# A change to a kernel

A Trainium2 kernel in Tile for eight cores. Each change is traced through the code before it is run; then its result is given, and at the end why.

## The inputs

From the reference program:

~~~python
kernel_name = 'mk_hybrid_d1_jaxref_r8_d2a28d'
~~~

The reference program's inputs, by name, type and shape, before any split over the cores:

~~~text
L0_attn_a_x: bfloat16 [32, 256, 128]
L0_attn_a_W_qkv: bfloat16 [384, 128]
L0_attn_a_b_qkv: bfloat16 [384]
L0_attn_a_W_out: bfloat16 [128, 128]
L0_attn_a_b_out: bfloat16 [128]
L0_attn_b_Wq: bfloat16 [128, 128]
L0_attn_b_Wk: bfloat16 [128, 128]
L0_attn_b_Wv: bfloat16 [128, 128]
L0_attn_b_Wp: bfloat16 [128, 128]
L0_attn_b_pos_emb_k: bfloat16 [256, 8]
L0_ffn_gate_w: bfloat16 [32, 128]
L0_ffn_gate_bias: bfloat16 [32]
L0_ffn_w_gate: bfloat16 [32, 64, 128]
L0_ffn_w_up: bfloat16 [32, 64, 128]
L0_ffn_w_down: bfloat16 [32, 128, 64]
L0_ffn_sh_gate: bfloat16 [128, 128]
L0_ffn_sh_up: bfloat16 [128, 128]
L0_ffn_sh_down: bfloat16 [128, 128]
~~~

## The kernel

This version passes the check below. Parts that the changes do not touch are left out, as marked.

~~~python
from contextlib import contextmanager
import numpy as np
import concourse.bass as bass
from concourse import mybir
F32 = mybir.dt.float32
BF = mybir.dt.bfloat16
F16 = mybir.dt.float16
ALU = mybir.AluOpType
AF = mybir.ActivationFunctionType
AX = mybir.AxisListType
PSUM = bass.MemoryType.PSUM
NB = 4
NT = 8
TOPK = 76
N_COUNT = 5
Z0 = 0.575
BRK = 0.4
# ... lines 18 to 24 stand in the diff
def input_shard_spec():
    return {"L0_attn_a_x": (("core_a", "core_b", "hbm"), None, None)}
class Net:
    def __init__(self, tc, ins, pools):
        self.tc, self.nc, self.ins = tc, tc.nc, {k: v[tuple(slice(None) for _ in v.shape)] for k, v in ins.items()}
        self.cst, self.big, self.wk, self.sm, self.ps = pools
# ... lines 31 to 33 left out
    def bank(self):
        return self.pu.tile([128, 512], F32, name="bank", tag="bank", bufs=6)
    @contextmanager
    def units(self):
        with self.tc.tile_pool(name="tmp", bufs=1) as self.tmp, self.tc.tile_pool(name="psu", bufs=1, space=PSUM) as self.pu:
            yield
    def misc(self, dt=F32, cols=512):
        return self.ps.tile([128, cols], dt, name="misc", tag="misc", bufs=2)
    def ev(self, out, in_, eng=None):
        if eng is None:
            self.flip ^= 1
            eng = "a" if self.flip else "v"
        if eng == "a":
            self.nc.scalar.copy(out, in_)
        else:
            self.nc.vector.tensor_copy(out, in_)
    def const(self, arr, name, dt):
        t = self.cst.tile(list(arr.shape), dt, name=name)
# ... lines 52 to 54 left out
    def load(self, ap, shape, name, dt=BF):
        t = self.cst.tile(shape, dt, name=name)
        self.nc.sync.dma_start(out=t[:], in_=ap)
        return t
    def tpose(self, dst, blocks, eng=None, dt=BF):
# ... lines 60 to 68 left out
    def setup(self):
        nc, ins = self.nc, self.ins
        self.xb = self.load(ins["L0_attn_a_x"].rearrange("b (p s) d -> p b (s d)", p=128), [128, NB, 256], "xb")
        self.mhalf = self.cst.tile([128, 8], F32, name="mhalf")
        nc.vector.memset(self.mhalf[:], -0.5)
        self.identf = self.const(np.eye(128), "identf", F32)
# ... lines 75 to 77 left out
        brow = self.load(ins["L0_attn_a_b_qkv"].unsqueeze(0), [1, 384], "brow")
# ... lines 79 to 82 left out
        self.h0 = self.ln()
# ... lines 84 to 91 left out
        self.gsel = self.const(gsel, "gsel", BF)
# ... lines 93 to 95 left out
        wT = self.cst.tile([128, 4, 128], BF, name="wT")
        self.tpose(wT[:].rearrange("p c o -> p (c o)"), [wq[:, 0, :], wq[:, 1, :], wq[:, 2, :], wo[:]])
        self.wvT, self.woT = wT[:, 2, :], wT[:, 3, :]
        self.wqP = self.cst.tile([128, 4, 4, 32], BF, name="wqP")
        self.wkP = self.cst.tile([128, 4, 4, 32], BF, name="wkP")
        self.bqP = self.cst.tile([1, 4, 4, 32], BF, name="bqP")
        for t in (self.wkP, self.wqP, self.bqP):
            nc.gpsimd.memset(t[:], 0.0)
        for i in range(3):
            e = slice(8 * i + 8, 8 * i + 16)
            nc.vector.tensor_copy(self.wkP[:, :, :, e], wT[:, 1, :].rearrange("p (b g d) -> p b g d", g=4, d=8))
            nc.vector.tensor_copy(self.wqP[:, :, :, e], wT[:, 0, :].rearrange("p (b g d) -> p b g d", g=4, d=8))
            nc.vector.tensor_copy(self.bqP[:, :, :, e], brow[:, 0:128].rearrange("p (b g d) -> p b g d", g=4, d=8))
        self.ones = self.cst.tile([128, 512], BF, name="ones")
        nc.gpsimd.memset(self.ones[:], 1.0)
        self.bvrow = brow[:, 256:384]
# ... lines 112 to 114 left out
        pb = self.misc()
        for hb in range(4):
            nc.tensor.matmul(
                pb[:, hb : hb + 1], lhsT=self.bqP[:, hb].rearrange("p g d -> p (g d)"), rhs=self.ones[0:1, 0:1],
                start=(hb == 0), stop=(hb == 3), skip_group_check=True,
            )
        self.qbias = self.cst.tile([128, 4], F32, name="qbias")
# ... lines 122 to 127 stand in the diff
        nc.gpsimd.memset(self.hund[:], 100.0)
        self.ej = self.cst.tile([128, 8, 32], BF, name="ej")
# ... lines 130 to 137 stand in the diff
        nc.gpsimd.memset(self.ones32[:], 0.0)
        for i in range(4):
            nc.gpsimd.memset(self.ones32[:, i, 8 * i : 8 * i + 8], 1.0)
        self.woP = self.padded_out(self.wo, "woP")
    def padded_out(self, w, name):
        nc = self.nc
        wp = self.cst.tile([128, 4, 4, 8], BF, name=name + "p")
        nc.vector.tensor_copy(wp[:], w[:].rearrange("p (b g d) -> p g b d", g=4, d=8))
        o = self.cst.tile([128, 128], F32, name=name)
        self.tpose(o, [wp[:].rearrange("p g b d -> p (g b d)")])
        return o
    def setup_ffn(self):
        nc, ins = self.nc, self.ins
        wd = self.big.tile([128, 32, 64], BF, name="wld", tag="wld", bufs=1)
        nc.sync.dma_start(out=wd[:], in_=ins["L0_ffn_w_down"].rearrange("e h i -> h e i"))
        gw = self.load(ins["L0_ffn_gate_w"], [32, 128], "gw")
        gb = self.load(ins["L0_ffn_gate_bias"].unsqueeze(0), [1, 32], "gb")
        self.gT = self.cst.tile([128, 17, 128], BF, name="gT")
        self.uT = self.cst.tile([128, 17, 128], BF, name="uT")
        self.dT = self.cst.tile([128, 17, 128], BF, name="dT")
        tr = nc.sync.dma_start_transpose
        for t, w, sh in ((self.gT, "gate", "gate"), (self.uT, "up", "up")):
            tr(out=t[:, 0:16, :].rearrange("p c o -> p (c o)").unsqueeze(1), in_=ins["L0_ffn_w_" + w].rearrange("e i h -> (e i) h"))
            tr(out=t[:, 16:17, :], in_=ins["L0_ffn_sh_" + sh])
        tr(out=self.dT[:, 0:16, :], in_=wd[:].rearrange("p e i -> p (e i)"))
        tr(out=self.dT[:, 16:17, :], in_=ins["L0_ffn_sh_down"])
        p = self.misc(BF, 1024)
        nc.tensor.transpose(p[:, 0:32], gw[:], self.ident[0:32, 0:32])
        self.gwT = self.cst.tile([128, 32], F32, name="gwT")
        nc.vector.tensor_copy(self.gwT[:], p[:, 0:32])
        pb = self.misc()
        nc.tensor.matmul(pb[:, 0:32], lhsT=self.ones[0:1, 0:128], rhs=gb[:], start=True, stop=True)
        self.gbias = self.cst.tile([128, 32], F32, name="gbias")
# ... lines 171 to 179 left out
    def setup_b(self):
        nc, ins = self.nc, self.ins
# ... lines 182 to 212 left out
    def ln(self):
        nc = self.nc
        h = self.wk.tile([128, NT, 128], F32, name="h", tag="h", bufs=1)
        st = self.sm.tile([128, NT, 6], F32, name="st", tag="st")
        mv = self.sm.tile([128, NT, 2], F32, name="mv", tag="mv")
        rs = self.sm.tile([128, NT, 1], F32, name="rs", tag="rs")
        for half in range(2):
            r = range(half * 4, half * 4 + 4)
            for t in r:
                nc.vector.bn_stats(st[:, t, :], self.x[:, t, :])
                nc.vector.bn_aggr(mv[:, t, :], st[:, t, :])
            s = slice(half * 4, half * 4 + 4)
            nc.gpsimd.tensor_scalar(rs[:, s, :], mv[:, s, 1:2], 1e-5, None, op0=ALU.add)
            nc.gpsimd.tensor_tensor(rs[:, s, :], rs[:, s, :], self.mhalf[:, 0:4].unsqueeze(2), op=ALU.pow)
            for t in r:
                nc.vector.tensor_scalar(
                    h[:, t, :], self.x[:, t, :], mv[:, t, 0:1], rs[:, t, :], op0=ALU.subtract, op1=ALU.mult
                )
        return h
# ... lines 232 to 249 left out
    def qk_rows(self, wP, hh, hlo, c, bias, name):
# ... lines 251 to 254 left out
        for hb in range(4):
            u = self.unit()
            for w, first in ((hh, True), (hlo, False)):
                for n in range(2):
                    cs = slice(n * 512, n * 512 + 512)
                    nc.tensor.matmul(u[:, cs], lhsT=wP[:, hb, :], rhs=w[:, cs], start=first, stop=not first)
            r1 = self.tmp.tile([128, 1024], F16, name="r1", tag="r1", bufs=2)
            nc.scalar.activation(r1[:], u[:], AF.Identity, scale=c, bias=bc[:, hb : hb + 1])
            v4 = lambda t: t[:].rearrange("p (b s) -> p b s", b=NB)
            nc.vector.scalar_tensor_tensor(o[:, :, hb, :], v4(u), bias[:, hb : hb + 1], v4(r1), op0=ALU.add, op1=ALU.subtract)
        return o
    def v_rows(self, hT, hlo, wvT, brow):
        nc = self.nc
        v = self.v32
        for half in range(2):
            p = self.misc()
            for i in range(4):
# ... lines 272 to 274 left out
                nc.tensor.matmul(o, lhsT=hlo[:, t * 128 : t * 128 + 128], rhs=wvT, start=False, stop=(i == 3 and brow is None))
                if brow is not None:
                    nc.tensor.matmul(o, lhsT=self.ones[0:1, 0:128], rhs=brow, start=False, stop=(i == 3))
# ... lines 278 to 283 left out
    def av(self, o, b, hb, c0, n, src, first):
        nc = self.nc
        for tt in range(2):
            for k in range(2):
                for g in range(4):
                    nc.tensor.matmul(
                        o[32 * g : 32 * g + 32, k * 256 + c0 : k * 256 + c0 + n],
                        lhsT=self.ones32[:, hb, :] if k else self.v32[:, 2 * b + tt, hb * 4 + g, :],
# ... lines 292 to 303 stand in the diff
    def attn_proj(self, on, b, wP, brow):
        nc = self.nc
        po = self.misc()
        for s in range(2):
            p = po[:, s * 128 : s * 128 + 128]
            nc.tensor.matmul(p, lhsT=on[:, s:256:2], rhs=wP[:], start=(s == 0), stop=(s == 1 and brow is None), skip_group_check=True)
            if brow is not None:
                nc.tensor.matmul(p, lhsT=self.ones[0:1, 0:128], rhs=brow, start=False, stop=(s == 1), skip_group_check=True)
        xs = self.x[:, 2 * b : 2 * b + 2, :].rearrange("p t d -> p (t d)")
        nc.vector.tensor_tensor(xs, xs, po[:, 0:256], op=ALU.add)
# ... lines 314 to 326 stand in the diff
        wkf = self.wkP[:].rearrange("p b g d -> p (b g d)")
        hcr = self.tmp.tile([128, 1024], F16, name="hcr", tag="hcr", bufs=1)
        self.tpose(hcr, [hc[:, t * 128 : t * 128 + 128] for t in range(NT)], dt=F16)
        pc = self.misc()
        for b in range(NB):
# ... lines 332 to 334 left out
        cov = self.tmp.tile([128, 4, 128], BF, name="cov", tag="cov", bufs=1)
        nc.scalar.activation(cov[:].rearrange("p b d -> p (b d)"), pc[:], AF.Copy, scale=1.0 / 256.0)
        q = self.qk_rows(self.wqP[:].rearrange("p b g d -> p b (g d)"), hT, hTl, self.cq, self.qbias[:], "qP")
        cms = []
        for b in range(NB):
            u = self.unit()
            nc.tensor.matmul(u[:, 0:512], lhsT=cov[:, b, :], rhs=wkf, start=True, stop=True)
            g1 = self.tmp.tile([128, 512], BF, name="g1", tag="g1", bufs=2)
            self.ev(g1[:], u[:, 0:512])
            for hb in range(4):
                nc.tensor.matmul(
                    u[:, 512 + hb * 128 : 640 + hb * 128], lhsT=g1[:, hb * 128 : hb * 128 + 128], rhs=wk[:, hb, :],
                    start=(hb == 0), stop=(hb == 3),
                )
            cm = self.tmp.tile([128, 4, 128], BF, name="cm", tag="cm", bufs=4)
            nc.vector.tensor_tensor(
                cm[:], u[:, 512:1024].rearrange("p (b d) -> p b d", b=4),
                self.blkmask[:].unsqueeze(1).to_broadcast([128, 4, 128]), op=ALU.mult,
            )
            cms.append(cm)
        pv = [self.misc(), self.misc()]
        for b in range(NB):
# ... lines 357 to 362 left out
            z = self.tmp.tile([128, 4, 256], BF, name="z", tag="z", bufs=2)
            nc.vector.tensor_tensor(
                z[:], y[:].rearrange("p (b s) -> p b s", b=4), q[:, b], op=ALU.mult
            )
            for s in range(2):
                for hb in range(4):
                    j = (b % 2) * 4 + hb
                    nc.tensor.matmul(
                        pv[b // 2][:, 0:64].rearrange("p (t g j) -> p t g j", t=2, g=4)[:, s, :, j],
# ... lines 372 to 380 stand in the diff
        return [(b, hb, gp) for b in (2 * hf, 2 * hf + 1) for hb in range(4) for gp in range(2)]
# ... lines 382 to 387 stand in the diff
        for s in range(2):
            nc.tensor.transpose(p[:, s * 128 : s * 128 + 128], d["ts"][:, s].rearrange("p g j -> p (g j)"), self.ident16[:])
        T = self.wk.tile([128, 256], F16, name="T", tag="T%d" % hf, bufs=2)
        nc.vector.tensor_copy(T[:], p[:, 0:256])
        for g in range(4):
            for part in range(parts):
                r = 32 * g + 8 * part
                (nc.gpsimd if g % 2 else nc.sync).dma_start(
                    out=q[32 * g + part : 32 * g + part + 1, 2 * hf : 2 * hf + 2].rearrange("p b h s -> p (b h) s"),
                    in_=T[r : r + 8, :],
                )
    def set_T(self, d, src):
        nc = self.nc
        nc.vector.tensor_copy(d["ts"][:, :, :, 0:8], self.tv(src))
        nc.vector.tensor_copy(self.tv(d["tc"][:, 0, :]), d["ts"][:, :, :, 0:8])
    def emit_uT(self, q, k, b, hb, gs, us):
        for tt in range(2):
            for g, u in zip(gs, us):
                r = slice(32 * g, 32 * g + 32)
                self.nc.tensor.matmul(
                    u[:, tt * 256 : tt * 256 + 256], lhsT=k[r, b, hb, tt * 128 : tt * 128 + 128], rhs=q[r, b, hb, :],
                    start=(tt == 0), stop=(tt == 1), tile_position=(32 * g, 0),
                )
    def uT2(self, q, k, b, hb, gp):
        u = self.unit()
        self.emit_uT(q, k, b, hb, (2 * gp, 2 * gp + 1), (u[:, 0:512], u[:, 512:1024]))
        return u
    def mask(self, m, u, act, tie=True):
        nc = self.nc
        if act:
            nc.scalar.activation(m, u, AF.Sigmoid, scale=1e30, bias=self.hund[:] if tie else 0.0)
        else:
            nc.vector.tensor_scalar(m, u, 0.0, None, op0=ALU.is_ge)
    def cnt(self, pc, b, hb, ms, first, last):
        j = (b % 2) * 4 + hb
        for tt in range(2):
# ... lines 424 to 428 left out
    def cnt_copy(self, pc):
        nc = self.nc
        c16 = self.sm.tile([128, 256], F16, name="c16", tag="c16", bufs=2)
        nc.vector.tensor_copy(c16[:], pc[:, 0:256])
        return c16
    def cnt_T(self, c16):
        nc = self.nc
        p = self.misc(F16, 1024)
# ... lines 437 to 439 left out
    def update(self, d, pc):
# ... lines 441 to 443 left out
        V.tensor_scalar(tc[:, 1, :].rearrange("p (q r) -> p q r", r=8), pc, 0.0, None, op0=ALU.add)
        yield
        V.tensor_scalar(tc[:, 2, :], tc[:, 1, :], -0.5, None, op0=ALU.add)
# ... lines 447 to 449 left out
        V.tensor_scalar(d["w2"][:, 0, :], tc[:, 1, :], 76.25, None, op0=ALU.is_le)
# ... lines 451 to 455 left out
        V.tensor_tensor(df[:], lo[:], hi[:], op=ALU.subtract)
        yield
        V.scalar_tensor_tensor(a, lo[:, 1, :], -72.25, df[:, 0, :], op0=ALU.add, op1=ALU.mult)
        V.reciprocal(df[:, 1, :], df[:, 1, :])
        yield
        V.tensor_tensor(a, a, df[:, 1, :], op=ALU.mult)
        yield
        V.tensor_tensor(a, lo[:, 0, :], a, op=ALU.subtract)
        yield
        V.tensor_copy(d["ts"][:, :, :, 0:8], self.tv(a))
# ... lines 466 to 472 stand in the diff
            d = {"hf": hf}
            for nm, n in (("tc", 3), ("lo", 2), ("hi", 2), ("df", 2), ("sd", 1), ("a", 1), ("b", 1)):
                d[nm] = self.sm.tile([128, n, 64], F32, name=nm + str(hf), tag=nm + str(hf), bufs=1)
            for nm in ("w1", "w2"):
                d[nm] = self.sm.tile([128, 1, 64], mybir.dt.int16, name=nm + str(hf), tag=nm + str(hf), bufs=1)
            d["ts"] = self.wk.tile([128, 2, 4, 32], F16, name="tsrc", tag="tsrc%d" % hf, bufs=1)
            nc.gpsimd.memset(d["ts"][:], 0.0)
# ... lines 480 to 485 stand in the diff
            nc.vector.memset(d["lo"][:, 1, :], 72.5 + 256 * 0.341 * BRK)
# ... lines 487 to 493 stand in the diff
            todo = []
            n = 0
            def flush():
                nonlocal todo
                for f in [f for t, f in todo if t <= n]:
                    f()
                todo = [x for x in todo if x[0] > n]
            for it in range(N_COUNT - 1):
                for hf in range(2):
                    box = {"m": {}}
                    for i in range(8):
                        b, hb = 2 * hf + i // 4, i % 4
                        us = [self.bank() for _ in range(4)]
                        self.emit_uT(q, k, b, hb, range(4), us)
                        for g in range(4):
                            m = self.tmp.tile([128, 2, 256], BF, name="m", tag="m", bufs=16)
                            self.mask(m[:].rearrange("p t s -> p (t s)"), us[g][:], g in (0, 2) or (g == 3 and i % 2), False)
                            box["m"][i, g] = m
                        n += 1
                        def cn(i=i, b=b, hb=hb, box=box):
                            if i == 0:
                                box["pc"] = self.misc()
                            self.cnt(box["pc"], b, hb, lambda g, tt: box["m"][i, g][:, tt, :], i == 0, i == 7)
                        todo.append((n + 1, cn))
# ... lines 518 to 520 left out
                    def cT(box=box, d=st[hf]):
                        box["up"] = self.update(d, self.cnt_T(box["c16"]))
                    def up(box=box):
                        for _ in range(4):
                            next(box["up"], None)
                    todo.append((n + 1, cC))
                    todo.append((n + 2, cT))
                    for t in range(3):
                        todo.append((n + 2 + t, up))
# ... lines 530 to 539 left out
    def attn_a_window(self, q, k, st):
# ... lines 541 to 566 left out
        with self.tc.manual_schedule(engines={PEE, ACTE, DVEE}):
            pcs = []
            for hf in range(2):
# ... lines 570 to 572 left out
                us = self.a_units(hf)
                for i in range(len(us) + 1):
                    ms = []
                    if i < len(us):
# ... lines 577 to 579 left out
                        for u in uu:
                            m = self.tmp.tile([128, 2, 256], BF, name="m", tag="m", bufs=16)
                            self.mask(m[:].rearrange("p t s -> p (t s)"), u[:], True)
                            ms.append(m)
                    self.keep_warm(pc, 12 if hf == 0 and i == 0 else 1, i == 0)
                    if prev:
                        (pb, phb, pgp), pms = prev
                        allm.append(pms)
                        window(pb, phb, pgp, pms)
                        if pgp == 1:
                            self.cnt(pc, pb, phb, lambda g, tt: allm[i - 2 + g // 2][g % 2][:, tt, :], i == 2, i == len(us))
                    if i < len(us):
                        prev = us[i], ms
                    if hf == 1 and i == 1:
                        c0 = self.cnt_copy(pcs[0])
                    if hf == 1 and i == 2:
                        c0 = self.cnt_T(c0)
                    if hf == 1 and i == 4:
                        self.finish(st[0], c0)
                    if hf == 1 and i == 8:
                        self.emit_T(q, st[0], 2)
                pcs.append(pc)
        return pcs
    def finish(self, d, pc):
# ... lines 604 to 606 left out
        a, bb, sd = (d[n][:, 0, :] for n in ("a", "b", "sd"))
        nc.vector.tensor_copy(c.rearrange("p (q r) -> p q r", r=8), pc)
        nc.vector.tensor_scalar(a, c, -1.0, float(TOPK), op0=ALU.mult, op1=ALU.add)
        eq = self.big.tile([128, 64, 8], F32, name="eq", tag="eq", bufs=1)
        nc.vector.tensor_tensor(
            eq[:], a.unsqueeze(2).to_broadcast([128, 64, 8]), self.iota8[:].unsqueeze(1).to_broadcast([128, 64, 8]), op=ALU.is_equal
        )
        Vf = self.Vs[d["hf"]][:].rearrange("p s g j e -> p (s g j) e")
        nc.vector.scalar_tensor_tensor(eq[:], Vf, -1e30, eq[:], op0=ALU.max, op1=ALU.mult)
        nc.vector.tensor_reduce(bb, eq[:], axis=AX.X, op=ALU.add)
        nc.vector.tensor_scalar(a, a, 0.5, -1e-6, op0=ALU.is_ge, op1=ALU.mult)
# ... lines 618 to 627 stand in the diff
            b, hb, _ = self.a_units(hf)[2 * n]
# ... lines 629 to 637 stand in the diff
                )
                pts.append(pt)
            return b, hb, pts
        def avs(b, hb, pts):
            if hb == 0:
                ons[b] = self.misc()
            self.av(ons[b], b, hb, 0, 256, lambda g, tt: pts[g][:, tt, :], hb == 0)
        with self.tc.manual_schedule(engines={PEE, ACTE, DVEE}):
            pend, out, onn = [], None, None
            for step in range(20):
                if step < 16:
                    pend.append(scores(step // 8, step % 8))
                if step >= 2 and pend:
                    cur = pend.pop(0)
                    avs(*cur)
                else:
                    cur = None
                if onn is not None:
# ... lines 656 to 677 stand in the diff
        u = self.unit()
        hl = hT[:].rearrange("p (n l) -> p l n", l=16)
        for hh in range(16):
            for i in range(4):
                for c in range(4):
                    nc.tensor.matmul(
                        u[32 * c : 32 * c + 32, hh * 64 : hh * 64 + 64], lhsT=self.wz[:, hh, 24 - 8 * i : 56 - 8 * i], rhs=hl[:, 4 * c + i, :],
                        start=(hh % 8 == 0 and i == 0), stop=(hh % 8 == 7 and i == 3), skip_group_check=True, tile_position=(0, 32 * c),
                    )
        qs = self.big.tile([128, 1024], F16, name="qs", tag="qs", bufs=1)
        self.ev(qs[:], u[:])
        BS = self.BS
        for l in range(16):
            (nc.sync if l % 2 else nc.gpsimd).dma_start(out=BS[8 * l : 8 * l + 8, l, :], in_=qs[8 * l : 8 * l + 8, :])
        q = self.qk_rows(self.wqPb[:].rearrange("p b g d -> p b (g d)"), hT, hTl, self.cq, self.zbias, "qP")
# ... lines 693 to 703 stand in the diff
                        o = u[:, gl * 512 : gl * 512 + 512].rearrange("p (h s) -> p h s", h=4)
                        for sb in range(8):
                            w0 = 128 * tt - 16 * (8 * s + sb) + 240
                            nc.tensor.matmul(
                                o[:, :, 16 * sb : 16 * sb + 16], lhsT=self.apos[:, w0 : w0 + 128], rhs=bs[:, 2 * gp + gl, :, :, b * 16 + 8 * s + sb],
                                start=(sb == 0), stop=False, skip_group_check=True,
                            )
                    for hb in range(4):
                        for gl in range(2):
                            g = 2 * gp + gl
                            r = slice(32 * g, 32 * g + 32)
                            nc.tensor.matmul(
                                u[:, gl * 512 + hb * 128 : gl * 512 + hb * 128 + 128], lhsT=k[r, b, hb, tt * 128 : tt * 128 + 128], rhs=q[r, b, hb, s * 128 : s * 128 + 128],
# ... lines 717 to 725 stand in the diff
                ons[b] = self.misc()
            for hb in range(4):
                self.av(ons[b], b, hb, s * 128, 128, lambda g, tt: pts[tt, g // 2][:, g % 2, hb, :], s == 0 and hb == 0)
            if s == 1:
# ... lines 730 to 741 stand in the diff
        hT = self.wk.tile([128, 1024], F16, name="hT", tag="hT0", bufs=1)
        hlo = self.wk.tile([128, 1024], F16, name="hT", tag="hT1", bufs=1)
        hs = (hT, hlo) if hp else (hT,)
        DT = F32 if hp else F16
        u = self.unit()
        for t in range(NT):
            nc.tensor.transpose(u[:, t * 128 : t * 128 + 128], h[:, t, :], self.identf[:])
        nc.vector.tensor_copy(hTf[:], u[:])
        nc.scalar.copy(hT[:], u[:])
        if hp:
            nc.vector.tensor_tensor(hlo[:], u[:], hT[:], op=ALU.subtract)
        pl = self.misc()
        for t in range(NT):
            nc.tensor.matmul(pl[:, t * 32 : t * 32 + 32], lhsT=hTf[:, t * 128 : t * 128 + 128], rhs=self.gwT[:], start=(t == 0), stop=(t == 7), skip_group_check=True)
        N = NT
        mk = lambda shape, nm: self.sm.tile(shape, F32, name=nm, tag="f_" + nm, bufs=1)
        sc, sb = mk([128, N, 32], "sc"), mk([128, N, 32], "sb")
        nc.scalar.activation(sc[:].rearrange("p t e -> p (t e)"), pl[:, 0:256], AF.Exp, scale=-1.0)
        nc.vector.tensor_scalar(sc[:], sc[:], 1.0, None, op0=ALU.add)
        nc.vector.reciprocal(sc[:], sc[:])
        nc.vector.tensor_tensor(sb[:], sc[:], self.gbias[:].unsqueeze(1).to_broadcast([128, N, 32]), op=ALU.add)
# ... lines 763 to 773 left out
        nc.vector.tensor_tensor(gsf, t1[:], t2[:], op=ALU.add)
        m8 = mk([128, N, 8], "m8")
        for t in range(N):
            nc.vector.max(m8[:, t, :], gs[:, t, :])
        gm = mk([128, N, 8], "gm")
        nc.vector.tensor_tensor(gm[:], gs[:], m8[:, :, 3:4].to_broadcast([128, N, 8]), op=ALU.is_ge)
        msk = mk([128, N, 32], "msk")
        nc.vector.tensor_tensor(
            msk[:].rearrange("p t (g e) -> p (t g) e", e=4), g4,
            gm[:].rearrange("p t g -> p (t g)").unsqueeze(2).to_broadcast([128, N * 8, 4]), op=ALU.mult,
        )
        rep = mk([128, N, 32], "rep")
        for t in range(N):
            nc.vector.max(m8[:, t, :], msk[:, t, :])
            nc.vector.match_replace(rep[:, t, :], m8[:, t, :], msk[:, t, :], 1e30)
        nc.vector.scalar_tensor_tensor(sc[:], rep[:], 1e29, sc[:], op0=ALU.is_ge, op1=ALU.mult)
        sm = mk([128, N, 1], "sm")
        nc.vector.tensor_reduce(sm[:], sc[:], axis=AX.X, op=ALU.add)
        nc.vector.tensor_scalar(sm[:], sm[:], 1e-20, None, op0=ALU.add)
        nc.vector.reciprocal(sm[:], sm[:])
        nc.vector.tensor_scalar(sm[:], sm[:], 2.5, None, op0=ALU.mult)
        cb = mk([128, N, 32], "cb")
        nc.vector.tensor_tensor(cb[:], sc[:], sm[:].to_broadcast([128, N, 32]), op=ALU.mult)
        ch = self.sm.tile([128, N, 64], F16, name="ch", tag="f_ch", bufs=1)
        nc.vector.tensor_copy(ch[:, :, 0:32], cb[:])
        nc.vector.tensor_tensor(ch[:, :, 32:64], cb[:], ch[:, :, 0:32], op=ALU.subtract)
        pT = self.misc(F16, 1024)
        for t in range(N):
            nc.tensor.transpose(pT[0:64, t * 128 : t * 128 + 128], ch[:, t, :], self.ident16[:])
        cT = self.sm.tile([64, 1024], F16, name="cT", tag="f_cT", bufs=1)
        nc.vector.tensor_copy(cT[:], pT[0:64, :])
        acc = [self.misc(), self.misc()]
        def proj(o, w, srcs):
            for n in range(2):
                for i, src in enumerate(srcs):
# ... lines 809 to 814 stand in the diff
            nc.scalar.activation(sg[:], ug[:], AF.Silu)
            uu = self.unit()
            proj(uu, self.uT[:, c, :], hs)
            a1 = self.big.tile([128, 1024], DT, name="a1", tag="a1" + str(hp), bufs=(6 if hp else 4))
            nc.vector.tensor_tensor(a1[:], uu[:], sg[:], op=ALU.mult)
            if c < 16:
                uc = self.unit()
                proj(uc, self.esel[:, c].rearrange("p a i -> p (a i)"), (cT,))
                a2 = self.big.tile([128, 1024], DT, name="a2", tag="a2" + str(hp), bufs=2)
                if hp:
                    nc.vector.tensor_tensor(a2[:], a1[:], uc[:], op=ALU.mult)
                else:
                    cs = self.big.tile([128, 1024], F16, name="cs", tag="cs", bufs=2)
                    nc.scalar.copy(cs[:], uc[:])
                    nc.vector.tensor_tensor(a2[:], a1[:], cs[:], op=ALU.mult)
            else:
                a2 = a1
            if hp:
                ah = self.big.tile([128, 1024], F16, name="ah", tag="ah", bufs=2)
                nc.scalar.copy(ah[:], a2[:])
                al = self.big.tile([128, 1024], F16, name="al", tag="al", bufs=2)
                nc.gpsimd.tensor_tensor(al[:], a2[:], ah[:], op=ALU.subtract)
# ... lines 837 to 839 left out
            for t in range(NT):
                for pi, src in enumerate(parts):
                    nc.tensor.matmul(
                        acc[t // 4][:, (t % 4) * 128 : (t % 4) * 128 + 128], lhsT=src[:, t * 128 : t * 128 + 128], rhs=dT[:, c, :],
                        start=(c == 16 and t % 4 == 0 and pi == 0), stop=(c == 15 and t % 4 == 3 and pi == len(parts) - 1), skip_group_check=True,
                    )
# ... lines 846 to 851 stand in the diff
        tc.tile_pool(name="wk", bufs=1) as wk,
# ... lines 853 to 875 stand in the diff
    out = net.out
    mine = pool.tile([128, NT * 128], BF, name="mine")
    every = pool.tile([128, 8, NT * 128], BF, name="every")
    nc.vector.tensor_copy(mine[:], net.x[:].rearrange("p t d -> p (t d)"))
    with tc.collective(replica_groups=[list(range(8))], shared_outs=[every[:]], sems=1) as cc:
# ... lines 881 to 887 left out
def kernel(tc, ins, outs):
    def st(net, pool):
        net.out = outs[0]
        store_gather(net, pool)
    network(tc, ins, st)
~~~

## The check

Each version is built for the chip and then run in the instruction-level simulator with its race detector on. The run must end, and the outputs must be finite and agree with the reference within bounds. A version can fail by a data race, a semaphore race, a deadlock, NaN or inf, wrong values, a read of memory that it has not written, or a refusal by the build. The simulator fills memory that was never written with NaN and refuses most reads of bytes that still belong to an earlier tile. Tile gives a tile its slot at its first write; tiles of one tag take their slots in the order in which the code first writes them, while other ready work may be reordered; a deadlock over slots is found when the kernel is built. The race detector takes semaphore waits and drains, with what follows from them, as order. Queue order serves between TensorE's matmuls and transposes, except in the row-tile case below; on another engine it does not order a compute instruction's write after an earlier compute instruction's read, whatever the distance. It also counts as data races, when nothing orders them, two engines on one PSUM bank and 32-partition quadrant, reads included; two matmuls from different row tiles of one tiling mode into one bank and quadrant; and two Pool instructions in which different Q7 cores both read or both write the same 16 partitions, the cores being counted from each operand's start partition. A wait on an engine's compute instruction covers its earlier compute instructions. Most reads of SBUF or PSUM bytes last written under another tensor's name are refused, padding included.

## Change 1, to the kernel above

~~~diff
--- before.py
+++ after.py
@@ -18,7 +18,11 @@
 BIG = float(2.0**60)
 SA = float(128**-0.5)
 SB = float(8**-0.5)
-CSH = 50.0
+CSH = 32.0
+SAFE = 1e25
+CLAMP = 60.0
+ASH = 60.0
+AMAX = 78.0
 PEE, ACTE, DVEE = mybir.EngineType.PE, mybir.EngineType.Activation, mybir.EngineType.DVE
 def use_act(i):
     return i % 5 not in (1, 3)
@@ -122,6 +126,10 @@
         nc.vector.tensor_copy(self.qbias[:], pb[:, 0:4])
     def setup_late(self):
         nc = self.nc
+        self.identf1 = self.cst.tile([128, 1], F32, name="identf1")
+        nc.gpsimd.memset(self.identf1[:], 1.0)
+        self.ones32a = self.cst.tile([128, 128], F32, name="ones32a")
+        nc.gpsimd.memset(self.ones32a[:], 1.0)
         self.nbig = self.const(-BIG * np.eye(128), "nbig", BF)
         self.iota8 = self.const(np.tile(np.arange(1, 9, dtype=np.float32), (128, 1)), "iota8", F32)
         self.hund = self.cst.tile([128, 1], F32, name="hund")
@@ -130,8 +138,6 @@
         nc.gpsimd.memset(self.ej[:], 0.0)
         for j in range(8):
             nc.gpsimd.memset(self.ej[:, j, j : j + 1], 1.0)
-        self.cshift = self.cst.tile([128, 1], F32, name="cshift")
-        nc.gpsimd.memset(self.cshift[:], -CSH)
         self.v32 = self.cst.tile([128, NT, 16, 32], F32, name="v32")
         nc.gpsimd.memset(self.v32[:], 0.0)
         self.ones32 = self.cst.tile([128, 4, 32], F32, name="ones32")
@@ -292,12 +298,40 @@
                         rhs=src(g, tt), start=(first and tt == 0 and k == 0), stop=False,
                         skip_group_check=True, tile_position=(0, 32 * g),
                     )
+    def failed(self):
+        nc = self.nc
+        ok = self.cst.tile([128, 16], F32, name="ok")
+        nc.vector.tensor_scalar(ok[:, 0:4], self.chk[:, 0:4], 1e36, None, op0=ALU.is_le)
+        nc.vector.tensor_scalar(ok[:, 4:13], self.chk[:, 4:13], SAFE, None, op0=ALU.is_le)
+        c = self.cst.tile([128, 2, 64], F32, name="cdev")
+        for d in self.st:
+            nc.vector.tensor_scalar(c[:, d["hf"], :], d["tc"][:, 1, :], TOPK - 4.0, None, op0=ALU.subtract)
+        nc.vector.tensor_tensor(c[:], c[:], c[:], op=ALU.mult)
+        nc.vector.tensor_reduce(ok[:, 13:14], c[:].rearrange("p h n -> p (h n)"), axis=AX.X, op=ALU.max)
+        nc.vector.tensor_reduce(ok[:, 14:15], c[:].rearrange("p h n -> p (h n)"), axis=AX.X, op=ALU.add)
+        nc.vector.tensor_scalar(ok[:, 13:14], ok[:, 13:14], 16.5, None, op0=ALU.is_le)
+        nc.vector.tensor_scalar(ok[:, 14:15], ok[:, 14:15], 16.5 * 128, None, op0=ALU.is_le)
+        p = self.misc()
+        nc.tensor.matmul(p[0:1, 0:15], lhsT=self.identf1[:], rhs=ok[:, 0:15], start=True, stop=True)
+        n = self.cst.tile([1, 1], F32, name="nok")
+        nc.vector.tensor_reduce(n[:], p[0:1, 0:15], axis=AX.X, op=ALU.add)
+        flag = self.cst.tile([1, 1], mybir.dt.int32, name="flag")
+        nc.vector.tensor_scalar(flag[:], n[:], 128.0 * 15 - 0.5, None, op0=ALU.is_lt)
+        self.flag = flag
     def attn_out(self, o, b, wP, brow):
-        self.attn_proj(self.attn_norm(o), b, wP, brow)
-    def attn_norm(self, o):
+        self.attn_proj(self.attn_norm(o, b), b, wP, brow)
+    def attn_norm(self, o, b):
         nc = self.nc
         rc = self.sm.tile([128, 256], F32, name="rc", tag="rc", bufs=2)
-        nc.vector.reciprocal(rc[:], o[:, 256:512])
+        junk = self.sm.tile([128, 256], BF, name="junk", tag="junk", bufs=2)
+        if self.ab:
+            nc.vector.tensor_scalar(rc[:], o[:, 256:512], 1e-30, None, op0=ALU.max)
+            nc.vector.reciprocal(rc[:], rc[:])
+        else:
+            nc.vector.reciprocal(rc[:], o[:, 256:512])
+        nc.scalar.activation(junk[:], o[:, 256:512], AF.Copy, accum_out=self.chk[:, 4 * self.ab + b : 4 * self.ab + b + 1])
+        if self.ab:
+            nc.scalar.activation(junk[:], rc[:], AF.Copy, accum_out=self.chk[:, 8 + b : 9 + b])
         on = self.sm.tile([128, 256], F32, name="on", tag="on", bufs=2)
         nc.vector.tensor_tensor(on[:], o[:, 0:256], rc[:], op=ALU.mult)
         return on
@@ -314,13 +348,59 @@
     def attn_a(self):
         with self.units():
             q, k, st = self.attn_a_pre()
+            self.a_scale(st)
             self.setup_ffn()
             self.setup_b()
         with self.units():
             self.attn_a_counts(q, k, st)
             pcs = self.attn_a_window(q, k, st)
             self.attn_a_final(q, k, st, pcs)
-    def attn_a_pre(self):
+        self.st = st
+    def attn_a_exact(self):
+        nc = self.nc
+        with self.units():
+            q, k, st = self.attn_a_pre(True)
+        with self.units():
+            q2 = self.big.tile([128, NB, 4, 256], F16, name="q2", tag="q2", bufs=1)
+            nc.vector.tensor_copy(q2[:], q[:])
+            mx = [self.big.tile([128, 2, 4, 8], F32, name="mx", tag="mx%d" % hf, bufs=1) for hf in range(2)]
+            for b in range(NB):
+                d = st[b // 2]
+                for hb in range(4):
+                    j = (b % 2) * 4 + hb
+                    for g in range(4):
+                        r = slice(32 * g, 32 * g + 32)
+                        for s in range(2):
+                            u = self.bank()
+                            nc.tensor.matmul(
+                                u[:, 0:256], lhsT=q[r, b, hb, s * 128 : s * 128 + 128], rhs=k[r, b, hb, :],
+                                start=True, stop=True, tile_position=(32 * g, 0),
+                            )
+                            z = self.tmp.tile([128, 256], F32, name="z", tag="z", bufs=4)
+                            nc.scalar.copy(z[:], u[:, 0:256])
+                            m8 = self.tmp.tile([128, 8], F32, name="m8", tag="m8", bufs=4)
+                            for i in range(TOPK // 8 + 1):
+                                nc.vector.max(m8[:], z[:])
+                                if i == 0:
+                                    nc.vector.tensor_copy(mx[b // 2][:, s, g, j : j + 1], m8[:, 0:1])
+                                if i < TOPK // 8:
+                                    nc.vector.match_replace(z[:], m8[:], z[:], -3e38)
+                            e = TOPK % 8 - 1
+                            nc.vector.tensor_copy(self.tv(d["a"][:, 0, :])[:, s, g, j : j + 1], m8[:, e : e + 1])
+            for d in st:
+                a, t = d["a"][:, 0, :], d["b"][:, 0, :]
+                nc.vector.scalar_tensor_tensor(t, d["sd"][:, 0, :], -1e-6, a, op0=ALU.mult, op1=ALU.add)
+                self.split_T(d, self.tv(t))
+                self.emit_T(q, d, 2)
+                self.split_T(d, mx[d["hf"]][:])
+                self.emit_T(q2, d, 2)
+            self.attn_a_final(q, k, st, None, q2)
+    def split_T(self, d, t):
+        nc = self.nc
+        ts = d["ts"]
+        nc.vector.tensor_copy(ts[:, :, :, 0:8], t)
+        nc.vector.tensor_tensor(ts[:, :, :, 8:16], t, ts[:, :, :, 0:8], op=ALU.subtract)
+    def attn_a_pre(self, exact=False):
         nc = self.nc
         hT, hTl, hc, hcl = self.h_transposed(self.h0)
         wk = self.wkP[:].rearrange("p b g d -> p b (g d)")
@@ -372,9 +452,10 @@
                         lhsT=z[:, hb, s * 128 : s * 128 + 128], rhs=self.gsel[:],
                         start=(b % 2 == 0 and s == 0 and hb == 0), stop=(b % 2 == 1 and s == 1 and hb == 3),
                     )
-        st = self.attn_a_init(q, pv)
+        st = self.attn_a_init(q, pv, exact)
         k = self.qk_rows(wk, hc, hcl, self.ck, self.kbias, "kP")
-        self.setup_late()
+        if not exact:
+            self.setup_late()
         self.v_rows(hT, hTl, self.wvT, self.bvrow)
         return q, k, st
     def a_units(self, hf):
@@ -382,6 +463,17 @@
     @staticmethod
     def tv(t):
         return t.rearrange("p (t g j) -> p t g j", t=2, g=4)
+    def a_scale(self, st):
+        nc = self.nc
+        m = self.sm.tile([128, 2], F32, name="sdm", tag="sdm", bufs=1)
+        for d in st:
+            nc.vector.tensor_reduce(m[:, d["hf"] : d["hf"] + 1], d["sd"][:, 0, :], axis=AX.X, op=ALU.max)
+        nc.vector.tensor_scalar(m[:], m[:], (AMAX + ASH) / (16.8 * SA), None, op0=ALU.is_gt)
+        nc.vector.tensor_tensor(m[:, 0:1], m[:, 0:1], m[:, 1:2], op=ALU.add)
+        p = self.misc()
+        nc.tensor.matmul(p[:, 0:1], lhsT=self.ones32a[:], rhs=m[:, 0:1], start=True, stop=True)
+        nc.vector.tensor_scalar(self.chk[:, 12:13], p[:, 0:1], 1e30, None, op0=ALU.mult)
+        nc.vector.tensor_scalar(self.asc[:], p[:, 0:1], 0.5, SA, op0=ALU.is_lt, op1=ALU.mult)
     def emit_T(self, q, d, parts):
         nc, hf = self.nc, d["hf"]
         p = self.misc(F16, 1024)
@@ -466,7 +558,7 @@
         yield
         V.tensor_copy(self.tv(tc[:, 0, :]), d["ts"][:, :, :, 0:8])
         yield
-    def attn_a_init(self, q, pv):
+    def attn_a_init(self, q, pv, exact):
         nc = self.nc
         st = []
         for hf in range(2):
@@ -480,6 +572,9 @@
             sd = d["sd"][:, 0, :]
             nc.vector.tensor_scalar(sd, pv[hf][:, 0:64], 0.0, 1e-20, op0=ALU.max, op1=ALU.add)
             nc.scalar.activation(sd, sd, AF.Sqrt)
+            st.append(d)
+            if exact:
+                continue
             nc.vector.tensor_scalar(d["b"][:, 0, :], sd, Z0, None, op0=ALU.mult)
             nc.vector.tensor_scalar(d["lo"][:, 0, :], sd, Z0 - BRK, None, op0=ALU.mult)
             nc.vector.tensor_scalar(d["hi"][:, 0, :], sd, Z0 + BRK, None, op0=ALU.mult)
@@ -487,7 +582,6 @@
             nc.vector.memset(d["hi"][:, 1, :], 72.5 - 256 * 0.341 * BRK)
             self.set_T(d, d["b"][:, 0, :])
             self.emit_T(q, d, 1)
-            st.append(d)
         return st
     def attn_a_counts(self, q, k, st):
         with self.tc.manual_schedule(engines={PEE, ACTE, DVEE}):
@@ -618,10 +712,8 @@
         nc.vector.tensor_tensor(a, a, sd, op=ALU.mult)
         nc.vector.tensor_tensor(bb, bb, a, op=ALU.add)
         nc.vector.tensor_tensor(t, t, bb, op=ALU.add)
-        ts = d["ts"]
-        nc.vector.tensor_copy(ts[:, :, :, 0:8], self.tv(t))
-        nc.vector.tensor_tensor(ts[:, :, :, 8:16], self.tv(t), ts[:, :, :, 0:8], op=ALU.subtract)
-    def attn_a_final(self, q, k, st, pcs):
+        self.split_T(d, self.tv(t))
+    def attn_a_final(self, q, k, st, pcs, q2=None):
         nc = self.nc
         ons = {}
         def scores(hf, n):
@@ -629,9 +721,13 @@
             pts = []
             us = [self.bank() for _ in range(4)]
             self.emit_uT(q, k, b, hb, range(4), us)
-            for u in us:
+            for g, u in enumerate(us):
                 e = self.tmp.tile([128, 512], F32, name="ET", tag="ET", bufs=4)
-                nc.scalar.activation(e[:], u[:], AF.Exp, scale=SA)
+                ue = u
+                if q2 is not None:
+                    ue = self.bank()
+                    self.emit_uT(q2, k, b, hb, [g], [ue])
+                nc.scalar.activation(e[:], ue[:], AF.Exp, scale=self.asc[:] if q2 is None else SA, bias=-ASH if q2 is None else 0.0)
                 pt = self.tmp.tile([128, 2, 256], F32, name="pt", tag="pt", bufs=12)
                 nc.vector.scalar_tensor_tensor(
                     pt[:].rearrange("p t s -> p (t s)"), u[:], 0.0, e[:], op0=ALU.is_ge, op1=ALU.mult,
@@ -656,22 +752,24 @@
                     self.attn_proj(onn, out, self.woP, self.borow[:])
                     onn = out = None
                 if out is not None:
-                    onn = self.attn_norm(ons[out])
+                    onn = self.attn_norm(ons[out], out)
                 if cur and cur[1] == 3:
                     out = cur[0]
+                if q2 is not None:
+                    continue
                 if step == 0:
                     c1 = self.cnt_T(self.cnt_copy(pcs[1]))
                 if step == 1:
                     self.finish(st[1], c1)
                 if step == 4:
                     self.emit_T(q, st[1], 2)
-    def attn_b(self):
+    def attn_b(self, exact=False):
         with self.units():
-            self.attn_b_()
-    def ffn(self, hp):
+            self.attn_b_(exact)
+    def ffn(self, hp, hook=None):
         with self.units():
-            self.ffn_(hp)
-    def attn_b_(self):
+            self.ffn_(hp, hook)
+    def attn_b_(self, exact):
         nc = self.nc
         h = self.ln()
         hT, hTl, hc, hcl = self.h_transposed(h)
@@ -693,11 +791,9 @@
         k = self.qk_rows(self.wkPb[:].rearrange("p b g d -> p b (g d)"), hc, hcl, self.ck, self.kbias, "kP")
         self.v_rows(hT, hTl, self.wbT[:, 2, :], None)
         bs = BS[:].rearrange("p l (b g n) -> p g b l n", b=4, g=4)
-        def scores(b, s):
-            s0 = b * 256 + s * 128
+        def scores(b, s, use):
             pts = {}
             for tt in range(2):
-                t0 = b * 256 + tt * 128
                 for gp in range(2):
                     u = self.unit()
                     for gl in range(2):
@@ -717,9 +813,30 @@
                                 start=False, stop=(hb == 3), skip_group_check=True, tile_position=(32 * g, 0),
                             )
                     pt = self.big.tile([128, 2, 4, 128], F32, name="ptb", tag="ptb", bufs=8)
-                    nc.scalar.activation(pt[:].rearrange("p g h s -> p (g h s)"), u[:], AF.Exp, scale=SB, bias=self.cshift[:])
+                    use(pt[:].rearrange("p g h s -> p (g h s)"), u[:])
                     pts[tt, gp] = pt
             return b, s, pts
+        def expo(pt, u):
+            nc.vector.tensor_scalar(pt, u, (CSH + CLAMP) / SB, None, op0=ALU.min)
+            nc.scalar.activation(pt, pt, AF.Exp, scale=SB, bias=0.0 if exact else -CSH)
+        if exact:
+            for hf in range(2):
+                ts = self.wk.tile([128, 2, 4, 32], F16, name="tsrc", tag="tsrc%d" % hf, bufs=1)
+                nc.gpsimd.memset(ts[:], 0.0)
+                mx = self.big.tile([128, 2, 4, 8], F32, name="mx", tag="mx", bufs=1)
+                for b in (2 * hf, 2 * hf + 1):
+                    for s in range(2):
+                        _, _, pts = scores(b, s, nc.scalar.copy)
+                        for g in range(4):
+                            for hb in range(4):
+                                p = self.misc()
+                                for tt in range(2):
+                                    nc.tensor.transpose(p[:, tt * 128 : tt * 128 + 128], pts[tt, g // 2][:, g % 2, hb, :], self.identf[:])
+                                j = (b % 2) * 4 + hb
+                                nc.vector.tensor_reduce(mx[:, s, g, j : j + 1], p[:, 0:256], axis=AX.X, op=ALU.max)
+                d = {"hf": hf, "ts": ts}
+                self.split_T(d, mx[:])
+                self.emit_T(q, d, 2)
         ons = {}
         def finish(b, s, pts):
             if s == 0:
@@ -730,12 +847,12 @@
                 self.attn_out(ons[b], b, self.wpP, None)
         prev = None
         for n in range(8):
-            cur = scores(n // 2, n % 2)
+            cur = scores(n // 2, n % 2, expo)
             if prev:
                 finish(*prev)
             prev = cur
         finish(*prev)
-    def ffn_(self, hp):
+    def ffn_(self, hp, hook):
         nc = self.nc
         h = self.ln()
         hTf = self.big.tile([128, 1024], F32, name="hTf", tag="hTf", bufs=1)
@@ -809,6 +926,8 @@
                     nc.tensor.matmul(o[:, n * 512 : n * 512 + 512], lhsT=w, rhs=src[:, n * 512 : n * 512 + 512], start=(i == 0), stop=(i == len(srcs) - 1))
         dT = self.dT
         for c in [16] + list(range(16)):
+            if hook and c == 8:
+                hook()
             ug = self.unit()
             proj(ug, self.gT[:, c, :], hs)
             sg = self.big.tile([128, 1024], DT, name="sg", tag="sg" + str(hp), bufs=2)
@@ -846,6 +965,31 @@
         for i in range(2):
             xs = self.x[:, 4 * i : 4 * i + 4, :].rearrange("p t d -> p (t d)")
             nc.vector.tensor_tensor(xs, xs, acc[i][:], op=ALU.add)
+def layers(net, exact):
+    tc = net.tc
+    with tc.tile_pool(name="bigA", bufs=1) as big:
+        net.big = big
+        net.ab = 0
+        if exact:
+            net.nc.vector.tensor_copy(net.x[:].rearrange("p t d -> p (t d)"), net.xb[:].rearrange("p b d -> p (b d)"))
+            net.h0 = net.ln()
+            net.attn_a_exact()
+        else:
+            net.setup()
+            net.attn_a()
+    with tc.tile_pool(name="bigBS", bufs=1) as bsp:
+        net.BS = bsp.tile([128, 16, 1024], F16, name="BS")
+        net.nc.gpsimd.memset(net.BS[:].bitcast(F32), 0.0)
+        with tc.tile_pool(name="bigB", bufs=1) as big:
+            net.big = big
+            net.ffn(True)
+        with tc.tile_pool(name="bigC", bufs=1) as big:
+            net.big = big
+            net.ab = 1
+            net.attn_b(exact)
+    with tc.tile_pool(name="bigD", bufs=1) as big:
+        net.big = big
+        net.ffn(False, None if exact else net.failed)
 def network(tc, ins, store):
     with (
         tc.tile_pool(name="cst", bufs=1) as cst,
@@ -853,23 +997,12 @@
         tc.tile_pool(name="sm", bufs=1) as sm,
         tc.tile_pool(name="ps", bufs=1, space=PSUM) as ps,
     ):
-        with tc.tile_pool(name="bigA", bufs=1) as big:
-            net = Net(tc, ins, (cst, big, wk, sm, ps))
-            net.setup()
-            net.attn_a()
-        with tc.tile_pool(name="bigBS", bufs=1) as bsp:
-            net.BS = bsp.tile([128, 16, 1024], F16, name="BS")
-            nc = tc.nc
-            nc.gpsimd.memset(net.BS[:].bitcast(F32), 0.0)
-            with tc.tile_pool(name="bigB", bufs=1) as big:
-                net.big = big
-                net.ffn(True)
-            with tc.tile_pool(name="bigC", bufs=1) as big:
-                net.big = big
-                net.attn_b()
-        with tc.tile_pool(name="bigD", bufs=1) as big:
-            net.big = big
-            net.ffn(False)
+        net = Net(tc, ins, (cst, None, wk, sm, ps))
+        net.chk = cst.tile([128, 13], F32, name="chk")
+        net.asc = cst.tile([128, 1], F32, name="asc")
+        layers(net, False)
+        with tc.If(tc.nc.values_load(net.flag[0:1, 0:1], min_val=0, max_val=1) != 0):
+            layers(net, True)
         store(net, cst)
 def store_gather(net, pool):
     tc, nc = net.tc, net.nc
~~~

### Trace

1. Hunks in order.
 - Constants: `CSH` 50 to 32; `SAFE`, `CLAMP`, `ASH`, `AMAX` are new.
 - `setup_late`: adds `identf1` [128,1] and `ones32a` [128,128]; drops `cshift`.
 - `failed` is new: `ok`, `cdev`, `nok`, `flag` in `cst`, one `misc` bank.
 - `attn_norm`: takes `b`; adds `junk` (2 × 512 B) and accumulator writes into `chk`.
 - `attn_a`: calls `a_scale`, keeps `self.st`. `attn_a_exact` and `split_T` are new.
 - `attn_a_pre` and `attn_a_init`: take `exact`.
 - `a_scale` is new: `sdm`, one `misc`, writes `chk[:,12]` and `asc`.
 - `attn_a_final`: takes `q2`, an extra `bank`, a pointer scale and float bias.
 - `attn_b_`: `use` callback, `expo`, exact maxima.
 - `ffn_`: hook at `c == 8`. `layers` and `network`: `tc.If` around a second pass.

2. Is `chk` [128,13] fully written before `failed` reads it? `4 * self.ab + b` with `net.ab = 0` gives columns 0 to 3; with `ab = 1` it gives 4 to 7; `8 + b` gives 8 to 11; `a_scale` writes 12. Each `b` in 0..3 reaches `attn_norm` once per phase: attention a via `onn = self.attn_norm(ons[out], out)`, attention b via `attn_out`, which passes `b`. In attention a, head 3 of the last unit is popped at step 17, `out` is set there, normed at 18 and projected at 19, inside `range(20)`. All 13 columns have a writer.

3. `ok` has 16 columns: 0:4, 4:13, 13 and 14 are written, and the matmul reads `ok[:, 0:15]`. Column 15 is never read. `cdev` gets both halves, since `d["hf"]` is 0 and 1. `tc[:,1,:]` is written by `update`. Whether `finish` also puts its final count there lies in left-out lines; a larger deviation would only raise the flag. The output is `p[0:1, 0:15]`, with contraction over 128 partitions and `identf1` as [128,1], legal for FP32. Only those 15 values are read back.

4. Does the hook deadlock over `misc`? This is the sharpest place. `acc = [self.misc(), self.misc()]` takes both slots of `bufs=2` from the first trip, c = 16. The loop runs 16, 0, 1, ..., 7, and at c = 8 `hook()` asks for a third tile, `p`. Slots are given at first write, so the PE matmul into `p` needs one `acc` released.
 The release follows the add `xs, xs, acc[i][:]`, which follows the c = 15 matmuls. Do those depend on `p`? They use `unit()` tiles, `big` tiles and `acc`; none reads `ok`, `p` or `flag`. No later `misc` tile is first written inside this `ffn_`, and this function has no `manual_schedule`. Other ready PE work may go ahead of the blocked matmul, so c = 8..15 finish, the add releases `acc[0]`, and then `p` is written. The hook's result slides to the end, but no cycle is formed.

5. `a_scale` runs after `attn_a_pre()`, whose non-exact path calls `setup_late`, so `ones32a` is written. `sdm` columns 0 and 1 come from two reduces; the threshold covers both and the sum goes to column 0. The matmul writes `p[:, 0:1]`, and both readers take exactly that column. `asc` is therefore written before `attn_a_final`.

6. `scale=self.asc[:]` with `bias=-ASH`, and `bias=-CSH` in `expo`: are these operands legal? The Trainium skill's ScalarE activation page says that scale and bias may each be an immediate or a [128,1] pointer. The printed code had used tiles for nonzero biases (`hund`, `cshift`), so the builder's handling of a float -60.0 or -32.0 is the unproved part here. The hardware rule admits it.

7. Numeric range in attention a: selected `u >= 0` gives at least exp(-60) = 8.8e-27, so 76 of them sum above 6e-25 and the reciprocal is below 2e24. Numerator and denominator share the factor, so the quotient is unchanged. Unselected entries are multiplied by 0; `AMAX` bounds the exponent at 78, exp about 7e33, finite. If `asc` becomes 0, column 12 is at least 1e30, above `SAFE`, and the flag rises.

8. Attention b: `min` at (32+60)/SB bounds the exponent at 60, about 1e26. The DVE reads PSUM and writes the F32 SBUF `pt`, then ACT runs in place; both are tracked accesses. Underflowed rows are caught by `max 1e-30` and then `SAFE` on the sum of `rc`. Nothing becomes inf.

9. `attn_norm` adds an ACT read of the bank that the DVE also reads. PSUM collisions count even read against read, but both are ordinary Tile accesses to one tensor. The same-bank pair is serialized, also under `manual_schedule`, which fixes order rather than removing waits. `junk` has no reader, and the accumulator lands in F32 `chk`.

10. Exact path banks. In `attn_a_final` with `q2`: four `us` plus `ue` for g = 0 and 1 fill 6 slots. The third `ue` needs a release; exp of g = 0 frees `ue0` and does not depend on later PE work. By the last g, `ue1` and `u0` are free too. `pt` with 12 buffers holds three units of four, as before. `continue` skips the uses of `pcs`, which is None.
 In exact attention b each `scores` takes 4 of 8 `ptb` slots. `misc` tiles are consumed one after another by the reduce.

11. Exact-path data: `attn_a_init` writes `ts` and `sd`, then continues; `a` is filled for every (s, g, j), `b` is written as `t`, and `lo`, `hi`, `tc` are not read. `q2` is copied from `q` before `emit_T(q, d, 2)` alters `q`. `net.x` is restored from `xb`, which lives in `cst`. `split_T` writes columns 0:8 and 8:16 of a zeroed `ts`.

12. Removed locals `s0` and `t0`: the printed body indexes with `s * 128`, `tt * 128` and `w0`, so nothing misses them. `cshift` has no remaining printed use. `Net` gets `big=None`, and `layers` sets it before `setup`.

13. Space: permanent growth is roughly 1.2 KiB in `cst` and 1 KiB in `sm`. `q2` is 4·4·256·2 = 8 KiB, in a pass without `wld` and `eq`. The total cannot be formed from the printed lines.

14. The `If`: `flag` is int32 0 or 1 in `cst`, written before `values_load`. Pools open and close inside. The store afterwards reads `net.x`, which is written on either branch. Cores may branch differently, but the exact path holds no collective; the gather comes after the block.

15. Weighing: no certain fault appears. The riskiest new access is the hook's matmul into a third `misc` tile, closed by `xs, xs, acc[i][:]`, whose inputs do not depend on it. After that come the float biases and the large conditional body at build time. The forecast is a pass, with a build refusal as the main alternative.

Verdict before the run: it passes the check (chance of passing: 64 in 100).

### Result

The version passed the check.

## Why change 1 passed

A near version was refused by the build:

~~~text
ValueError: Not enough space for pool "tmp" with 4 kb per partition, max_allocated=0 in MemoryType.SB. There was 1.1875 kb per partition left
Pool allocated at kernel.py:55
~~~

From that version to this one:

~~~diff
--- before.py
+++ after.py
@@ -129,6 +129,4 @@
         self.identf1 = self.cst.tile([128, 1], F32, name="identf1")
         nc.gpsimd.memset(self.identf1[:], 1.0)
-        self.ash = self.cst.tile([128, 1], F32, name="ash")
-        nc.gpsimd.memset(self.ash[:], -ASH)
         self.ones32a = self.cst.tile([128, 128], F32, name="ones32a")
         nc.gpsimd.memset(self.ones32a[:], 1.0)
@@ -141,6 +139,4 @@
         for j in range(8):
             nc.gpsimd.memset(self.ej[:, j, j : j + 1], 1.0)
-        self.cshift = self.cst.tile([128, 1], F32, name="cshift")
-        nc.gpsimd.memset(self.cshift[:], -CSH)
         self.v32 = self.cst.tile([128, NT, 16, 32], F32, name="v32")
         nc.gpsimd.memset(self.v32[:], 0.0)
@@ -732,5 +728,5 @@
                     ue = self.bank()
                     self.emit_uT(q2, k, b, hb, [g], [ue])
-                nc.scalar.activation(e[:], ue[:], AF.Exp, scale=self.asc[:] if q2 is None else SA, bias=self.ash[:] if q2 is None else 0.0)
+                nc.scalar.activation(e[:], ue[:], AF.Exp, scale=self.asc[:] if q2 is None else SA, bias=-ASH if q2 is None else 0.0)
                 pt = self.tmp.tile([128, 2, 256], F32, name="pt", tag="pt", bufs=12)
                 nc.vector.scalar_tensor_tensor(
@@ -822,7 +818,6 @@
             return b, s, pts
         def expo(pt, u):
-            uc = self.big.tile([128, 1024], F32, name="uc", tag="uc", bufs=2)
-            nc.vector.tensor_scalar(uc[:], u, (CSH + CLAMP) / SB, None, op0=ALU.min)
-            nc.scalar.activation(pt, uc[:], AF.Exp, scale=SB, bias=0.0 if exact else self.cshift[:])
+            nc.vector.tensor_scalar(pt, u, (CSH + CLAMP) / SB, None, op0=ALU.min)
+            nc.scalar.activation(pt, pt, AF.Exp, scale=SB, bias=0.0 if exact else -CSH)
         if exact:
             for hf in range(2):
~~~

The near version ran out of SBUF while attention b was open. It kept a second score buffer there: `uc = self.big.tile([128, 1024], F32, name="uc", tag="uc", bufs=2)`, which is 1024 × 4 × 2 = 8192 B per partition. This version writes the clamp into `pt` itself and runs `nc.scalar.activation(pt, pt, AF.Exp, ...)` in place, so of the score buffers only the eight `ptb` slots (32 KiB) remain.

The message gives the margin: pool "tmp" needed 4 KiB and 1.1875 KiB was left, so 2.8125 KiB was missing. The other lines that differ, `ash` and `cshift`, hold 4 B of data each, so they cannot supply it; `uc` can. The pool is likely attention b's `tmp`, since two `r1` slots of 1024 F16 make exactly 4 KiB; the message does not name the function. The rule, that open pools must fit the partition together, comes from the message.

The in-place pass is ordered because Tile tracks ACT's read of `pt` after the DVE write. The hook's third `misc` tile, with both `acc` slots held, makes no cycle: the remaining trips never read it. Whether the conditional exact pass was executed is not shown.

On a chip. No chip run of this version is shown, and a pass in the simulator leaves that open.

The trace in hindsight. The forecast was right. Step 4 settles the slot question, and its argument holds. The space question that refused the near version was left open: step 13, "The total cannot be formed from the printed lines", rested on left-out lines, and step 8, which notes that ACT runs in place on `pt`, does not draw from it that `expo` adds no buffer.

Step 8 is too wide in "bounds the exponent at 60": that holds with `bias=-CSH`. With `exact` the bias is 0.0, so the clamp allows 32 + 60 = 92, and exp(92), about 9e39, exceeds FP32; the maxima subtracted through `emit_T(q, d, 2)` keep that path finite.

Step 6's doubt about float biases is settled: the build accepts them. Steps 3 and 10 recount correctly.

To carry over. When a change inserts an elementwise pass before an activation in a nearly full SBUF phase, check whether it writes in place or adds a buffer, and count that buffer's bytes times `bufs` against all pools open then.
